# A change to a kernel

A Trainium2 kernel in raw Bass. Each change is traced through the code before it is run; then its result is given, and at the end why.

## The inputs

From the reference program:

~~~python
kernel_name = 'mk_conv_attn_hybrid_d2_conv_nchw128_r4_58730a'
~~~

The reference program's inputs, by name, type and shape:

~~~text
x: float32 [8, 32, 16, 16]
L0_conv_w_dw: float32 [16, 1, 5, 5]
L0_conv_ln_w: float32 [16]
L0_conv_w_off: float32 [3, 16]
L0_conv_wq: float32 [32, 32]
L0_conv_wk: float32 [32, 32]
L0_conv_wv: float32 [32, 32]
L0_conv_wo: float32 [32, 32]
L0_conv_rpe: float32 [4, 31, 31]
L1_ffn_gate_w: float32 [16, 32]
L1_ffn_gate_b: float32 [16]
L1_ffn_weight1: float32 [16, 33, 128]
L1_ffn_weight2: float32 [16, 129, 32]
~~~

## The kernel

This version passes the check below. Parts that the changes do not touch are left out, as marked.

~~~python
from contextlib import ExitStack
import numpy as np
import concourse.bass as bass
from concourse import mybir
F32 = mybir.dt.float32
BF16 = mybir.dt.bfloat16
U32 = mybir.dt.uint32
ALU = mybir.AluOpType
ACT = mybir.ActivationFunctionType
AX = mybir.AxisListType
P = 128
B, C = 8, 32
IMG = 16
M = IMG * IMG
NHALF = M // P
G = 2
GC = C // G
HG = 2
DH = C // (G * HG)
KS, STRIDE, PAD = 5, 4, 2
PADIMG = IMG + 2 * PAD
NK = IMG // STRIDE
N = NK * NK
RPE = 2 * IMG - 1
RPAD = RPE + 1
MAXSHIFT = 4
WIN = IMG + 1 + MAXSHIFT
NE, HID = 16, 128
E4 = P // C
EQ = NE // E4
TOPK = 8
NT = 2
B4 = B // NT
EPS = 1e-5
BUSY = {
# ... lines 36 to 39 left out
QK_SCALE = float(DH) ** -0.5
OFFSET = 1.0 / NK * 0.5 * (IMG - 1)
SCORE_BOUND = float(C)
TAKEN = -3e38
SQRT_SET, LN_EXP_SET, GELU_SET = 3, 6, 10
SHUT = 2.0 ** 40
def columns(*widths):
    places, at = {}, 0
    for name, width in widths:
        places[name] = (at, at + width)
        at += width
    return places, at
CONST_COLS, NCONST = columns(
# ... lines 53 to 57 left out
CONST_CUTS = (0, CONST_COLS["ident"][0], CONST_COLS["same_b4"][0], CONST_COLS["shut"][0], NCONST)
WEIGHT_COLS, NWEIGHT = columns(
    ("wq", G * C), ("dw", KS * KS), ("ln_w", 1), ("w_off", 3), ("wkvo", 3 * G * C), ("rpe", G * HG * RPAD),
    ("gate_w", NE), ("gate_b", 1), ("bias1", NE), ("bias2", C))
WEIGHT_CUT = WEIGHT_COLS["wkvo"][0]
def table_columns():
    half = 0.5 * (IMG - 1)
    at = half * ((0.5 / IMG * 2 - 1) - ((np.arange(NK) + 0.5) / NK * 2 - 1)) + IMG - 1
    least = np.floor(at - OFFSET).astype(int)
    assert (np.floor(at + OFFSET) - least).max() <= MAXSHIFT
    return least.tolist(), at - least
def shape_constants():
    c = np.zeros((P, NCONST), np.float32)
    def put(name, a):
        lo, hi = CONST_COLS[name]
        c[:, lo:hi] = np.broadcast_to(np.asarray(a, np.float64).reshape(len(a), -1), (P, hi - lo))
# ... lines 74 to 85 left out
    ref_y, ref_x = np.repeat(ref, NK), np.tile(ref, NK)
# ... lines 87 to 100 left out
def build(nc, x_in, consts_in, weights_in, w1_in, w2_in, out):
    with ExitStack() as ctx:
        def sb(name, shape, dt=F32):
            return ctx.enter_context(nc.sbuf_tensor(name, shape, dt))
        def sem(name):
            return ctx.enter_context(nc.semaphore(name))
        ps = ctx.enter_context(nc.psum_tensor("ps", [P, 8 * 512], F32))
        def bank(n, cols=512):
            return ps[:, 512 * n:512 * n + cols]
# ... lines 110 to 114 left out
        def const(name):
            lo, hi = CONST_COLS[name]
            return cst[:, lo:hi]
        def weight(name):
            lo, hi = WEIGHT_COLS[name]
            return wts[:, lo:hi]
        ident, same_b = const("ident"), const("same_b")
# ... lines 122 to 132 left out
        gate_blk = sb("gate_blk", [P, NT, NE, B])
# ... lines 134 to 186 left out
        ln_c = sb("ln_c", [P, NHALF, B, C])
        u = sb("u", [P, NHALF, B, C])
        ln_sq = sb("ln_sq", [P, NHALF, B, C + 1])
        ln_ss = sb("ln_ss", [P, NHALF, B])
        ln_log = sb("ln_log", [P, 2, NHALF, B])
        ln_rstd = sb("ln_rstd", [P, 2, NHALF, B])
        ones = sb("ones", [P, C])
        c_t = sb("c_t", [P, NT, M])
        x_conv = sb("x_conv", [P, NT, M])
        sum_c = sb("sum_c", [P, NT, M])
        u_sq = sb("u_sq", [P, NT, M])
        sum_sq = sb("sum_sq", [P, NT, M])
        sum_log = sb("sum_log", [P, NT, M])
        sum_rec = sb("sum_rec", [P, NT, M])
        o_t = sb("o_t", [P, NT, M])
        res_t = sb("res_t", [P, NT, M])
        t1 = sb("t1", [P, NHALF, B, C])
        t1_t = sb("t1_t", [P, NT, M])
        e_tok = sb("e_tok", [P, B, NHALF, M])
        ut = sb("ut", [P, NT, M])
# ... lines 207 to 225 left out
        t1t_ps = [bank(6 + h, NT * P).rearrange("p (t m) -> p t m", t=NT) for h in range(NHALF)]
        conv_ps = bank(0).rearrange("p (t m) -> p t m", t=NT)
        ct_ps = bank(1).rearrange("p (t m) -> p t m", t=NT)
        sum_ps = [bank(n, M) for n in (1, 7)]
        ot_ps = [bank(n, M) for n in (6, 0)]
        ss_ps = ps[:, 5 * 512 + M:5 * 512 + M + NHALF * B].rearrange("p (h b) -> p h b", h=NHALF)
        y_ps = [bank(n, M) for n in (1, 5)]
        qpad_ps = [bank(2 + g, PADIMG * PADIMG).rearrange("p (y x) -> p y x", y=PADIMG) for g in range(G)]
        q_ps = [qpad_ps[g][:, PAD:PAD + IMG, PAD:PAD + IMG] for g in range(G)]
        att_ps = [bank(2 + h, B * C) for h in range(NHALF)]
        raw_ps = bank(5, NHALF * P).rearrange("p (h e b) -> p h e b", h=NHALF, e=NE)
        g_ps = [bank(n, M) for n in (3, 2)]
        xs_ps = bank(4, G * P).rearrange("p (g n) -> p g n", g=G)
        kv_ps = [bank(n, G * P).rearrange("p (g n) -> p g n", g=G) for n in (5, 4)]
        vo_ps = bank(5).rearrange("p (g t j) -> p g t j", g=G, t=NT)
        voc_ps = bank(4).rearrange("p (g t j) -> p g t j", g=G, t=NT)
        u_ps = bank(4).rearrange("p (t h b c) -> p t h b c", t=NT, h=NHALF, b=B4)
        pickt_ps = [bank(n, P) for n in (4, 7)]
        recrow_ps = bank(2, P)[0:C]
        out2_ps = bank(7, C)
        pool_ps = ps[0:C, 4 * 512 + M:4 * 512 + M + P]
        cen_ps = bank(6, G * N)
        var_ps = bank(7, G * N)
        tx_ps = ps[:, 7 * 512 + 64:7 * 512 + 64 + G]
# ... lines 250 to 252 left out
        late_ps = ps[:, 1024:3072].rearrange("p (b h q) -> p b h q", b=B4, h=NHALF)
        def banks(pair, cols):
            return ps[:, 512 * pair[0]:512 * pair[0] + 1024].rearrange("p (b q) -> p b q", b=2)[:, :, 0:cols]
# ... lines 256 to 289 left out
        ln_c_ready, ln_sq_ready, ln_ss_ready, ln_log_ready, ln_rstd_ready = (
            sem("ln_c_ready"), sem("ln_sq_ready"), sem("ln_ss_ready"), sem("ln_log_ready"), sem("ln_rstd_ready"))
        t1_ready, t1_turned = sem("t1_ready"), sem("t1_turned")
        t1_copied = [sem(f"t1_copied{h}") for h in range(NHALF)]
        ones_set, c_turned, c_copied = sem("ones_set"), sem("c_turned"), sem("c_copied")
        conv_done, x_conv_ready = sem("conv_done"), sem("x_conv_ready")
        scores_done, exp_ready = sem("scores_done"), sem("exp_ready")
        sums_done, sum_c_ready, ot_done, ut_ready = sem("sums_done"), sem("sum_c_ready"), sem("ot_done"), sem("ut_ready")
        sum_sq_ready, u_sq_ready, ss_done = sem("sum_sq_ready"), sem("u_sq_ready"), sem("ss_done")
        sum_log_ready, sum_rec_ready = sem("sum_log_ready"), sem("sum_rec_ready")
        o_t_ready, res_ready = sem("o_t_ready"), sem("res_ready")
        u_turned, u_copied, raw_done, g_tok_ready = sem("u_turned"), sem("u_copied"), sem("raw_done"), sem("g_tok_ready")
# ... lines 302 to 309 left out
        def conv_view(g, i):
            rows = qpad_ps[g][:, STRIDE * i:STRIDE * i + KS, :]
            return bass.AP(tensor=rows.tensor, offset=rows.offset,
                           ap=[list(rows.ap[0]), [STRIDE, NK], [PADIMG, KS], [1, KS]])
        def hidden_diagonal():
            first = hidden_blk[:, :, 0, 0, :]
            return bass.AP(tensor=first.tensor, offset=first.offset,
                           ap=[list(first.ap[0]), [E4 * E4 * B, EQ], [E4 * B + B, E4], [1, B]])
        block = ctx.enter_context(nc.Block())
        def tap(engine, product, g, window, shift, weights, x0=0):
            return engine.tensor_tensor(
                product[:, g, :, :, x0:], window[:, :, x0 + shift:IMG + shift].rearrange("p (y h) x -> p h y x", h=HG),
                weights[:, g, x0:].unsqueeze(1).unsqueeze(1).to_broadcast([P, HG, IMG, IMG - x0]), ALU.mult)
        def centred_ps(h):
            return att_ps[h].rearrange("p (b c) -> p b c", b=B)
        def by_denominator(engine, h):
            return engine.tensor_tensor(d_prob[:, h], d_exp[:, h], d_rec[:, h].unsqueeze(2).to_broadcast([P, 32, N]),
                                        ALU.mult)
        @block.sync
        def _(sp):
            def load_const(n):
                cols = slice(CONST_CUTS[n], CONST_CUTS[n + 1])
                sp.dma_start(cst[:, cols], consts_in[:, cols]).then_inc(const_loaded[n], 16)
# ... lines 333 to 349 left out
            def link(ins):
                steps[0] += 1
                ins.then_inc(pool_step, 1)
                pool.wait_ge(pool_step, steps[0])
# ... lines 354 to 358 left out
            def blocks(dst, src, n_groups, width):
                return nc.gpsimd.tensor_tensor(
                    dst, src.unsqueeze(2).to_broadcast([P, n_groups, B, width]),
                    same_b.unsqueeze(1).unsqueeze(3).to_broadcast([P, n_groups, B, width]), ALU.mult)
# ... lines 363 to 417 left out
        def _(act):
            act.dma_start(x_sb[:, 1, :], x_in[1]).then_inc(x_loaded[1], 16)
            act.dma_start(wts[:, 0:WEIGHT_CUT], weights_in[:, 0:WEIGHT_CUT]).then_inc(weights_loaded[0], 16)
            def load_table(functions):
                nc.scalar.add_instruction(mybir.InstLoadActFuncSet(
                    name=nc.get_next_instruction_name(), act_func_set_id=functions, ins=[], outs=[]))
# ... lines 424 to 428 left out
            def copy_q(g):
                act.wait_ge(off_ready, g + 1)
                nc.scalar.activation(q_sb[:, g].rearrange("p (y x) -> p y x", y=IMG), q_ps[g],
                                     ACT.Copy).then_inc(q_copied, 1)
# ... lines 433 to 448 left out
            def distance(a, k, axis, place):
                act.wait_ge(points_ready, axis + 1)
                return nc.scalar.activation(a[:, k], points[:, axis], ACT.Abs, bias=const(place)[:, k:k + 1],
                                            scale=-1.0)
# ... lines 453 to 464 left out
            def copy_heads(w, ready):
                for hh in range(HG):
                    nc.scalar.activation(kv[:, w, :, :, hh], kv_ps[w].rearrange("p g (t j) -> p g t j", t=NT), ACT.Copy,
                                         scale=const("head")[:, hh:hh + 1]).then_inc(ready, 1)
# ... lines 469 to 474 left out
            act.wait_ge(d_sub_ready, 2)
            nc.scalar.activation(d_exp[:, 1], d_sub[:, 1], ACT.Exp).then_inc(d_exp_ready, 1)
            act.wait_ge(vo_done, 1)
            nc.scalar.activation(vo_c[:, :, :, :], voc_ps, ACT.Copy).then_inc(vo_copied, 1)
            for h in range(NHALF):
                act.wait_ge(prob_turned, h + 1)
                nc.scalar.activation(prob_t[:, h], pt_ps[:, h], ACT.Copy).then_inc(prob_copied, 1)
            act.wait_ge(vo_done, 2)
            nc.scalar.activation(vo[:, :, :, :], vo_ps, ACT.Copy).then_inc(vo_copied, 1)
            def inverse_root(h):
                act.wait_ge(ln_ss_ready, h + 1)
                nc.scalar.activation(ln_log[:, 0, h], ln_ss[:, h], ACT.Ln).then_inc(ln_log_ready, 1)
                act.wait_ge(ln_log_ready, h + 1)
                nc.scalar.activation(ln_rstd[:, 0, h], ln_log[:, 0, h], ACT.Exp, scale=-0.5).then_inc(ln_rstd_ready, 1)
            def square_centred(h):
                act.wait_ge(att_done, h + 1)
                nc.scalar.activation(ln_sq[:, h, :, 0:C], centred_ps(h), ACT.Square,
                                     scale=float(C) ** -0.5).then_inc(ln_sq_ready, 1)
            def keep_centred(h):
                nc.scalar.activation(ln_c[:, h], centred_ps(h), ACT.Copy).then_inc(ln_c_ready, 1)
            square_centred(0)
            keep_centred(0)
            square_centred(1)
            for h in range(NHALF):
                inverse_root(h)
            act.wait_ge(t1_turned, 1)
            nc.scalar.activation(t1_t[:, :, 0:P], t1t_ps[0], ACT.Copy).then_inc(t1_copied[0], 1)
            act.wait_ge(t1_ready, NHALF)
            keep_centred(1)
            def exponent(dst, scores):
                return nc.scalar.activation(dst, scores, ACT.Exp, bias=const("bound"))
            for h in range(NHALF):
                act.wait_ge(scores_done, h + 1)
                exponent(e_tok[:, 0:2, h], banks(first_banks[h], M)).then_inc(exp_ready, 1)
            act.wait_ge(scores_done, 3)
            exponent(e_tok[:, 2:4].rearrange("p b h q -> p b (h q)"), banks(second_banks, 512)).then_inc(exp_ready, 1)
            act.wait_ge(scores_done, 4)
            for h in range(NHALF):
                exponent(e_tok[:, B4:, h], late_ps[:, :, h]).then_inc(exp_ready, 1)
            def square_sums(t):
                act.wait_ge(sum_c_ready, t + 1)
                nc.scalar.activation(sum_sq[:, t], sum_ps[t], ACT.Square, scale=EPS ** 0.5).then_inc(sum_sq_ready, 1)
            def square_u(t):
                act.wait_ge(ut_ready, t + 1)
                nc.scalar.activation(u_sq[:, t], ut[:, t], ACT.Square).then_inc(u_sq_ready, 1)
            def log_sums(t):
                act.wait_ge(sum_c_ready, t + 1)
                nc.scalar.activation(sum_log[:, t], sum_ps[t], ACT.Ln).then_inc(sum_log_ready, 1)
            square_sums(0)
            square_u(0)
            square_sums(1)
            log_sums(0)
            square_u(1)
            act.wait_ge(ss_done, 1)
            nc.scalar.activation(ln_log[:, 1], ss_ps, ACT.Ln, scale=-1.0 / C).then_inc(ln_log_ready, 1)
            act.wait_ge(ln_log_ready, NHALF + 1)
            nc.scalar.activation(ln_rstd[:, 1], ln_log[:, 1], ACT.Exp, scale=-0.5).then_inc(ln_rstd_ready, 1)
            act.wait_ge(u_turned, 1)
            nc.scalar.activation(u[:, :, :, :].rearrange("p h (t b) c -> p t h b c", t=NT), u_ps, ACT.Copy).then_inc(
                u_copied, 1)
            log_sums(1)
            act.wait_ge(g_done, 2)
            act.wait_ge(g_low_ready, 1)
            nc.scalar.activation(g_exp[:, :], g_ps[1], ACT.Exp, bias=g_low[:, 0:1],
                                 accum_out=g_sum[:, 0:1]).then_inc(g_exp_ready, 1)
            act.wait_ge(sum_log_ready, NT)
            nc.scalar.activation(sum_rec[:, :, :], sum_log[:, :, :], ACT.Exp, scale=-1.0).then_inc(sum_rec_ready, 1)
            load_table(GELU_SET)
            act.wait_ge(hidden_zeroed, 1)
            act.wait_ge(hidden_done, 1)
            nc.scalar.activation(hidden_diagonal(), hid_ps, ACT.Gelu).then_inc(hidden_ready, 1)
            act.wait_ge(y_done, 2)
            nc.scalar.activation(y_sb[:, 1, :], y_ps[1], ACT.Copy).then_inc(act_step, 1)
            act.wait_ge(act_step, 1)
            act.dma_start(out[1], y_sb[:, 1, :]).then_inc(stored, 16)
        @block.tensor
        def _(pe):
            mm = nc.tensor.matmul
            def nx_rows(nx):
                return slice(nx * P // NK, (nx + 1) * P // NK)
            def keep_busy(wait, n_bank):
                for _ in range(BUSY[wait]):
                    mm(bank(n_bank, P), zeros[:, :], zeros[:, :], start=True, stop=True)
# ... lines 558 to 584 left out
            def offset(j, start=True):
                return mm(off_ps[j], weight("w_off")[:, j:j + 1].to_broadcast([P, P]), cols, start=start, stop=True)
# ... lines 587 to 616 left out
            def project(w):
                for g in range(G):
                    for gi in range(G):
                        last = mm(kv_ps[w][:, g], wblk[:, 1 + w, gi, g].rearrange("p b o -> p (b o)"), xs[:, gi],
                                  start=(gi == 0), stop=(gi == G - 1))
                return last
            def turn_on(part, g, h, start=False):
                for hh in range(HG):
                    last = mm(lg_ps[:, h, g, :, hh], part[:, g, hh, 8 * h:8 * h + 8].rearrange("p y x -> p (y x)"),
                              back_to_n[:, :].rearrange("p (t j) -> p t j", t=NT), start=(start and hh == 0),
                              stop=True, is_transpose=True, skip_group_check=True)
                return last
# ... lines 629 to 687 left out
            def convolve(t, g):
                return mm(conv_ps[:, t].rearrange("p (h m) -> p h m", h=NHALF), vo[:, g, t], prob_t[:, :, g, t],
                          start=(t == 0 and g == 0), stop=(g == G - 1), skip_group_check=True)
            def turn_c(h):
                pe.wait_ge(ln_c_ready, h + 1)
                for t in range(NT):
                    last = mm(ct_ps[:, t, h * P:(h + 1) * P], c_rows[:, h, P * t:P * t + P], ident,
                              start=(h == 0 and t == 0), stop=True, is_transpose=True, skip_group_check=True)
                return last
            def turn_t1(h):
                pe.wait_ge(t1_ready, h + 1)
                for t in range(NT):
                    last = nc.tensor.transpose(t1t_ps[h][:, t], t1_rows[:, h, P * t:P * t + P], ident)
                last.then_inc(t1_turned, 1)
# ... lines 702 to 711 left out
            def score(scores, b, h, start=True):
                rows = slice(C * (b % B4), C * (b % B4) + C)
                return mm(scores, t1_t[rows, b // B4, h * P:(h + 1) * P], t1_t[rows, b // B4, :], start=start,
                          stop=True, skip_group_check=True)
            def score_first(h):
                for b in range(2):
                    last = score(bank(first_banks[h][b], M), b, h)
                return last
            def score_second(h):
                for b in range(2, 4):
                    last = score(bank(second_banks[b - 2])[:, M * h:M * h + M], b, h, start=(h == 0))
                return last
            def attend(b, h):
                rows = slice(C * (b % B4), C * (b % B4) + C)
                return mm(ot_ps[b // B4][rows], t1[:, h, b], e_tok[:, b, h], start=(h == 0), stop=(h == NHALF - 1),
                          skip_group_check=True)
            def add_up(b, h):
                rows = slice(C * (b % B4), C * (b % B4) + C)
                return mm(sum_ps[b // B4][rows], ones[:, :], e_tok[:, b, h], start=(h == 0), stop=(h == NHALF - 1),
                          skip_group_check=True)
            def sum_squares(squares, t, start=False):
                for h in range(NHALF):
                    last = mm(ss_ps[:, h, B4 * t:B4 * t + B4], squares[:, t, h * P:(h + 1) * P], const("minus_b4"),
                              start=(start and h == 0), stop=True, skip_group_check=True)
                return last
            def turn_back(t):
                for h in range(NHALF):
                    last = mm(bank(4)[:, M * t + h * P:M * t + (h + 1) * P], ut[:, t, h * P:(h + 1) * P], ident,
                              start=(t == 0 and h == 0), stop=True, is_transpose=True, skip_group_check=True)
                return last
            def raw_logits(t):
                for h in range(NHALF):
                    last = mm(raw_ps[:, h].rearrange("p e b -> p (e b)"), ut[:, t, h * P:(h + 1) * P],
                              gate_blk[:, t].rearrange("p e b -> p (e b)"), start=False,
                              stop=(t == NT - 1), skip_group_check=True)
                return last
            for h in range(NHALF):
# ... lines 749 to 753 left out
            convolve(1, 1).then_inc(conv_done, 1)
            pe.wait_ge(ones_set, 1)
            pe.wait_ge(c_copied, NT)
            pe.wait_ge(exp_ready, 1)
            for b in range(2):
                add_up(b, 0)
            pe.wait_ge(exp_ready, NHALF)
            for h in range(NHALF):
                for b in range(B4, B):
                    last = score(late_ps[:, b - B4, h], b, h, start=(h == 0))
            last.then_inc(scores_done, 1)
            for b in range(2):
                add_up(b, 1)
            pe.wait_ge(exp_ready, NHALF + 1)
            for h in range(NHALF):
                for b in range(2, B4):
                    last = add_up(b, h)
            last.then_inc(sums_done, 1)
            for h in range(NHALF):
                for b in range(B4):
                    last = attend(b, h)
            last.then_inc(ot_done, 1)
            pe.wait_ge(x_conv_ready, 1)
            for h in range(NHALF):
                pe.wait_ge(exp_ready, NHALF + 1 + h + 1)
                for b in range(B4, B):
                    last = add_up(b, h)
                if h == NHALF - 1:
                    last.then_inc(sums_done, 1)
                for b in range(B4, B):
                    last = attend(b, h)
            last.then_inc(ot_done, 1)
            pe.wait_ge(sum_sq_ready, 1)
            sum_squares(sum_sq, 0, start=True)
            pe.wait_ge(u_sq_ready, 1)
            sum_squares(u_sq, 0)
            pe.wait_ge(sum_sq_ready, NT)
            sum_squares(sum_sq, 1)
            pe.wait_ge(gate_blk_ready, 1)
            raw_logits(0)
            pe.wait_ge(ut_ready, NT)
            raw_logits(1).then_inc(raw_done, 1)
            pe.wait_ge(u_sq_ready, NT)
            sum_squares(u_sq, 1).then_inc(ss_done, 1)
            def bias(n):
                mm(g_ps[n], ident, weight("gate_b").to_broadcast([P, M]), start=True, stop=False, skip_group_check=True)
            def turn_logits(n, h):
                pe.wait_ge(g_tok_ready, h + 1)
                return mm(g_ps[n][:, h * P:(h + 1) * P], g_tok[:, h].rearrange("p e b -> p (e b)"), ident, start=False,
                          stop=(h == NHALF - 1), is_transpose=True, skip_group_check=True)
            bias(0)
            turn_back(0)
            turn_back(1).then_inc(u_turned, 1)
            turn_logits(0, 0)
            turn_logits(0, 1).then_inc(g_done, 1)
            bias(1)
            turn_logits(1, 0)
            turn_logits(1, 1).then_inc(g_done, 1)
            keep_busy("g_low_ready", 5)
            pe.wait_ge(g_low_ready, 2)
            mm(hid_ps.rearrange("p q e b -> p (q e) b"), ident, weight("bias1").unsqueeze(2).to_broadcast([P, NE, B]),
               start=True, stop=False, skip_group_check=True)
            keep_busy("chosen_ready", 5)
            for h in range(NHALF):
                pe.wait_ge(chosen_ready, h + 1)
                nc.tensor.transpose(pickt_ps[h], chosen[:, h * P:(h + 1) * P], ident).then_inc(picked_turned, 1)
            pe.wait_ge(g_rec_ready, 1)
            mm(recrow_ps, g_rec[:, 0:1].to_broadcast([P, C]), ident, start=True, stop=True).then_inc(rec_spread, 1)
            for h in range(NHALF):
                pe.wait_ge(u_copied, 1)
                pe.wait_ge(picked_copied, h + 1)
                for b in range(B):
# ... lines 826 to 854 left out
        def _(dve):
            steps = [0]
            def link(ins):
                steps[0] += 1
                ins.then_inc(dve_step, 1)
                dve.wait_ge(dve_step, steps[0])
# ... lines 861 to 910 left out
            def shifted(g, width, mask, by):
                return nc.vector.copy_predicated(
                    row_ps[g][:, :, 0:width], mask.bitcast(U32).unsqueeze(2).to_broadcast([P, IMG * HG, width]),
                    row_ps[g][:, :, by:by + width])
# ... lines 915 to 947 left out
            def by_token(a):
                return a.unsqueeze(2).to_broadcast([P, B, C])
            dve.wait_ge(eps_set, 1)
            for h in range(NHALF):
                dve.wait_ge(ln_sq_ready, h + 1)
                reduce(ln_ss[:, h], ln_sq[:, h], AX.X, ALU.add).then_inc(ln_ss_ready, 1)
            dve.wait_ge(ln_c_ready, 1)
            for h in range(NHALF):
                dve.wait_ge(ln_rstd_ready, h + 1)
                tt(t1[:, h], centred_ps(h) if h else ln_c[:, h], by_token(ln_rstd[:, 0, h]),
                   ALU.mult).then_inc(t1_ready, 1)
            dve.wait_ge(t1_turned, 2)
            nc.vector.tensor_copy(t1_t[:, :, P:], t1t_ps[1]).then_inc(t1_copied[1], 1)
            dve.wait_ge(c_turned, 1)
            for t in range(NT):
                nc.vector.tensor_copy(c_t[:, t], ct_ps[:, t]).then_inc(c_copied, 1)
            dve.wait_ge(conv_done, 1)
            dve.wait_ge(x_nat_loaded, 16 * B)
            tt(x_conv[:, :, :], conv_ps, x_nat[:, :, :], ALU.add).then_inc(x_conv_ready, 1)
            for t in range(NT):
                dve.wait_ge(c_copied, t + 1)
                dve.wait_ge(sums_done, t + 1)
                tt(sum_c[:, t], sum_ps[t], c_t[:, t], ALU.mult).then_inc(sum_c_ready, 1)
                dve.wait_ge(sum_c_ready, t + 1)
                dve.wait_ge(ot_done, t + 1)
                tt(ut[:, t], ot_ps[t], sum_c[:, t], ALU.add).then_inc(ut_ready, 1)
            dve.wait_ge(raw_done, 1)
            dve.wait_ge(ln_rstd_ready, NHALF + 1)
            for h in range(NHALF):
                tt(g_tok[:, h], raw_ps[:, h], ln_rstd[:, 1, h].unsqueeze(1).to_broadcast([P, NE, B]),
                   ALU.mult).then_inc(g_tok_ready, 1)
            dve.wait_ge(g_done, 1)
            link(nc.vector.max(top[:, :], g_ps[0]))
            ts(g_low[:, :], top[:, 0:1], -1.0, None, ALU.mult).then_inc(g_low_ready, 1)
            nc.vector.match_replace(rest[:, :], top[:, :], g_ps[0], TAKEN).then_inc(g_low_ready, 1)
            dve.wait_ge(g_low_ready, 2)
            dve.wait_ge(g_exp_ready, 1)
            for h in range(NHALF):
                tokens = slice(P * h, P * h + P)
                stt(out=chosen[:, tokens], in0=rest[:, tokens], scalar=0.5 * TAKEN, in1=g_exp[:, tokens],
                    op0=ALU.is_le, op1=ALU.mult).then_inc(chosen_ready, 1)
                if h == 0:
                    nc.vector.reciprocal(g_rec[:, :], g_sum[:, :]).then_inc(g_rec_ready, 1)
            for h in range(NHALF):
                dve.wait_ge(picked_turned, h + 1)
                tt(picked_t[:, h].rearrange("p (e b) -> p e b", b=B), pickt_ps[h].rearrange("p (e b) -> p e b", b=B),
                   ln_rstd[:, 1, h].unsqueeze(1).to_broadcast([P, NE, B]), ALU.mult).then_inc(picked_copied, 1)
            dve.wait_ge(g_rec_ready, 1)
            dve.wait_ge(const_loaded[2], 16)
            ts(row_rec[:, :], const("row_b"), g_rec[:, 0:1], None, ALU.mult)
            dve.wait_ge(rec_spread, 1)
            link(nc.vector.tensor_copy(rec_row[:, :], recrow_ps))
            def divide(t):
                dve.wait_ge(sum_rec_ready, 1)
                return tt(o_t[:, t], ot_ps[t], sum_rec[:, t], ALU.mult).then_inc(o_t_ready, 1)
            divide(0)
            dve.wait_ge(pooled_zeroed, 1)
            dve.wait_ge(pooled_done, 1)
            for e in range(E4):
                tt(pooled[C * e:C * e + C, :, e, :],
                   pool_ps.rearrange("p (b q e) -> p e q b", q=EQ, e=E4)[:, e],
                   rec_row[:, :].rearrange("p (q e b) -> p e q b", q=EQ, e=E4)[:, e],
                   ALU.mult).then_inc(pooled_ready, 1)
            divide(1)
            dve.wait_ge(x_conv_ready, 1)
            for n, t in enumerate((1, 0)):
                dve.wait_ge(o_t_ready, NT if t else 1)
                tt(res_t[:, t], o_t[:, t], x_conv[:, t], ALU.add).then_inc(res_ready, 1)
            dve.wait_ge(out2_done, 1)
            for t in range(NT):
                batches = slice(B4 * t, B4 * t + B4)
                tt(out2_blk[:, batches], out2_ps.unsqueeze(1).to_broadcast([P, B4, C]),
                   row_rec[:, batches].unsqueeze(2).to_broadcast([P, B4, C]), ALU.mult).then_inc(out2_ready, 1)
            dve.wait_ge(y_done, 1)
            dve.wait_ge(res_ready, NT)
            tt(y_sb[:, 0, :], y_ps[0], res_t[:, 0], ALU.add).then_inc(y_ready, 1)
def kernel(x, L0_conv_w_dw, L0_conv_ln_w, L0_conv_w_off, L0_conv_wq, L0_conv_wk, L0_conv_wv, L0_conv_wo, L0_conv_rpe,
           L1_ffn_gate_w, L1_ffn_gate_b, L1_ffn_weight1, L1_ffn_weight2):
# ... lines 1026 to 1029 left out
    def put(name, a):
        lo, hi = WEIGHT_COLS[name]
        a = np.asarray(a).reshape(len(a), -1)
        w[:, lo:hi] = np.tile(a, (P // len(a), 1))
# ... lines 1034 to 1055 left out
    args = [nc.dram_tensor(name, a.shape, mybir.dt.from_np(a.dtype), kind="ExternalInput").ap()
            for name, a in arrays.items()]
    y = nc.dram_tensor("y", (NT, P, M), F32, kind="ExternalOutput").ap()
# ... lines 1059 to 1062 left out
~~~

## The check

Each version is built for the chip and then run in the instruction-level simulator with its race detector on. The run must end, and the outputs must be finite and agree with the reference within bounds. A version can fail by a data race, a semaphore race, a deadlock, NaN or inf, wrong values, a read of memory that it has not written, or a refusal by the build. The simulator fills memory that was never written with NaN and refuses most reads of bytes that still belong to an earlier tile.

## Change 1, to the kernel above

~~~diff
--- before.py
+++ after.py
@@ -187,10 +187,11 @@
         ln_c = sb("ln_c", [P, NHALF, B, C])
         u = sb("u", [P, NHALF, B, C])
         ln_sq = sb("ln_sq", [P, NHALF, B, C + 1])
-        ln_ss = sb("ln_ss", [P, NHALF, B])
+        ln_ss = sb("ln_ss", [P, 2, NHALF, B])
         ln_log = sb("ln_log", [P, 2, NHALF, B])
         ln_rstd = sb("ln_rstd", [P, 2, NHALF, B])
         ones = sb("ones", [P, C])
+        e_fold = sb("e_fold", [P, B4, M])
         c_t = sb("c_t", [P, NT, M])
         x_conv = sb("x_conv", [P, NT, M])
         sum_c = sb("sum_c", [P, NT, M])
@@ -226,24 +227,26 @@
         t1t_ps = [bank(6 + h, NT * P).rearrange("p (t m) -> p t m", t=NT) for h in range(NHALF)]
         conv_ps = bank(0).rearrange("p (t m) -> p t m", t=NT)
         ct_ps = bank(1).rearrange("p (t m) -> p t m", t=NT)
-        sum_ps = [bank(n, M) for n in (1, 7)]
-        ot_ps = [bank(n, M) for n in (6, 0)]
-        ss_ps = ps[:, 5 * 512 + M:5 * 512 + M + NHALF * B].rearrange("p (h b) -> p h b", h=NHALF)
+        early_sum_ps = bank(1, M)
+        early_ot_ps = ps[:, 512 + M:1024]
+        late_sums_ps = ps[:, 6 * 512:8 * 512].rearrange("p (q m) -> p q m", q=NHALF)[:, :, 0:P]
+        late_ot_ps = [ps[:, 512 * n + M:512 * n + M + P] for n in (6, 0)]
+        sq_ps = [bank(n, M) for n in (4, 2)]
         y_ps = [bank(n, M) for n in (1, 5)]
         qpad_ps = [bank(2 + g, PADIMG * PADIMG).rearrange("p (y x) -> p y x", y=PADIMG) for g in range(G)]
         q_ps = [qpad_ps[g][:, PAD:PAD + IMG, PAD:PAD + IMG] for g in range(G)]
         att_ps = [bank(2 + h, B * C) for h in range(NHALF)]
         raw_ps = bank(5, NHALF * P).rearrange("p (h e b) -> p h e b", h=NHALF, e=NE)
-        g_ps = [bank(n, M) for n in (3, 2)]
+        g_ps = [bank(n, M) for n in (3, 4)]
         xs_ps = bank(4, G * P).rearrange("p (g n) -> p g n", g=G)
         kv_ps = [bank(n, G * P).rearrange("p (g n) -> p g n", g=G) for n in (5, 4)]
         vo_ps = bank(5).rearrange("p (g t j) -> p g t j", g=G, t=NT)
         voc_ps = bank(4).rearrange("p (g t j) -> p g t j", g=G, t=NT)
-        u_ps = bank(4).rearrange("p (t h b c) -> p t h b c", t=NT, h=NHALF, b=B4)
-        pickt_ps = [bank(n, P) for n in (4, 7)]
-        recrow_ps = bank(2, P)[0:C]
+        u_ps = bank(2).rearrange("p (t h b c) -> p t h b c", t=NT, h=NHALF, b=B4)
+        pickt_ps = [bank(n, P) for n in (5, 7)]
+        recrow_ps = bank(6, P)[0:C]
         out2_ps = bank(7, C)
-        pool_ps = ps[0:C, 4 * 512 + M:4 * 512 + M + P]
+        pool_ps = bank(4, P)[0:C]
         cen_ps = bank(6, G * N)
         var_ps = bank(7, G * N)
         tx_ps = ps[:, 7 * 512 + 64:7 * 512 + 64 + G]
@@ -295,7 +298,8 @@
         conv_done, x_conv_ready = sem("conv_done"), sem("x_conv_ready")
         scores_done, exp_ready = sem("scores_done"), sem("exp_ready")
         sums_done, sum_c_ready, ot_done, ut_ready = sem("sums_done"), sem("sum_c_ready"), sem("ot_done"), sem("ut_ready")
-        sum_sq_ready, u_sq_ready, ss_done = sem("sum_sq_ready"), sem("u_sq_ready"), sem("ss_done")
+        folded_ready, u_sq_late_ready = sem("folded_ready"), sem("u_sq_late_ready")
+        sum_sq_ready, u_sq_ready, sq_turned = sem("sum_sq_ready"), sem("u_sq_ready"), sem("sq_turned")
         sum_log_ready, sum_rec_ready = sem("sum_log_ready"), sem("sum_rec_ready")
         o_t_ready, res_ready = sem("o_t_ready"), sem("res_ready")
         u_turned, u_copied, raw_done, g_tok_ready = sem("u_turned"), sem("u_copied"), sem("raw_done"), sem("g_tok_ready")
@@ -481,11 +485,12 @@
                 nc.scalar.activation(prob_t[:, h], pt_ps[:, h], ACT.Copy).then_inc(prob_copied, 1)
             act.wait_ge(vo_done, 2)
             nc.scalar.activation(vo[:, :, :, :], vo_ps, ACT.Copy).then_inc(vo_copied, 1)
-            def inverse_root(h):
-                act.wait_ge(ln_ss_ready, h + 1)
-                nc.scalar.activation(ln_log[:, 0, h], ln_ss[:, h], ACT.Ln).then_inc(ln_log_ready, 1)
-                act.wait_ge(ln_log_ready, h + 1)
-                nc.scalar.activation(ln_rstd[:, 0, h], ln_log[:, 0, h], ACT.Exp, scale=-0.5).then_inc(ln_rstd_ready, 1)
+            def inverse_root(k, h):
+                act.wait_ge(ln_ss_ready, NHALF * k + h + 1)
+                nc.scalar.activation(ln_log[:, k, h], ln_ss[:, k, h], ACT.Ln,
+                                     scale=1.0 / C if k else 1.0).then_inc(ln_log_ready, 1)
+                act.wait_ge(ln_log_ready, NHALF * k + h + 1)
+                nc.scalar.activation(ln_rstd[:, k, h], ln_log[:, k, h], ACT.Exp, scale=-0.5).then_inc(ln_rstd_ready, 1)
             def square_centred(h):
                 act.wait_ge(att_done, h + 1)
                 nc.scalar.activation(ln_sq[:, h, :, 0:C], centred_ps(h), ACT.Square,
@@ -496,7 +501,7 @@
             keep_centred(0)
             square_centred(1)
             for h in range(NHALF):
-                inverse_root(h)
+                inverse_root(0, h)
             act.wait_ge(t1_turned, 1)
             nc.scalar.activation(t1_t[:, :, 0:P], t1t_ps[0], ACT.Copy).then_inc(t1_copied[0], 1)
             act.wait_ge(t1_ready, NHALF)
@@ -509,34 +514,32 @@
             act.wait_ge(scores_done, 3)
             exponent(e_tok[:, 2:4].rearrange("p b h q -> p b (h q)"), banks(second_banks, 512)).then_inc(exp_ready, 1)
             act.wait_ge(scores_done, 4)
-            for h in range(NHALF):
-                exponent(e_tok[:, B4:, h], late_ps[:, :, h]).then_inc(exp_ready, 1)
-            def square_sums(t):
-                act.wait_ge(sum_c_ready, t + 1)
-                nc.scalar.activation(sum_sq[:, t], sum_ps[t], ACT.Square, scale=EPS ** 0.5).then_inc(sum_sq_ready, 1)
-            def square_u(t):
-                act.wait_ge(ut_ready, t + 1)
-                nc.scalar.activation(u_sq[:, t], ut[:, t], ACT.Square).then_inc(u_sq_ready, 1)
-            def log_sums(t):
-                act.wait_ge(sum_c_ready, t + 1)
-                nc.scalar.activation(sum_log[:, t], sum_ps[t], ACT.Ln).then_inc(sum_log_ready, 1)
-            square_sums(0)
-            square_u(0)
-            square_sums(1)
-            log_sums(0)
-            square_u(1)
-            act.wait_ge(ss_done, 1)
-            nc.scalar.activation(ln_log[:, 1], ss_ps, ACT.Ln, scale=-1.0 / C).then_inc(ln_log_ready, 1)
-            act.wait_ge(ln_log_ready, NHALF + 1)
-            nc.scalar.activation(ln_rstd[:, 1], ln_log[:, 1], ACT.Exp, scale=-0.5).then_inc(ln_rstd_ready, 1)
-            act.wait_ge(u_turned, 1)
-            nc.scalar.activation(u[:, :, :, :].rearrange("p h (t b) c -> p t h b c", t=NT), u_ps, ACT.Copy).then_inc(
-                u_copied, 1)
-            log_sums(1)
+            exponent(e_tok[:, B4:, 0], late_ps[:, :, 0]).then_inc(exp_ready, 1)
+            for q in range(NHALF):
+                queries = slice(P * q, P * q + P)
+                exponent(e_tok[:, B4:, 1, queries], late_ps[:, :, 1, queries]).then_inc(exp_ready, 1)
+            def square(dst, src, scale=1.0):
+                return nc.scalar.activation(dst, src, ACT.Square, scale=scale)
+            act.wait_ge(ut_ready, 1)
+            square(sum_sq[:, 0], early_sum_ps, EPS ** 0.5).then_inc(sum_sq_ready, 1)
+            square(u_sq[:, 0], ut[:, 0]).then_inc(u_sq_ready, 1)
+            act.wait_ge(ut_ready, 2)
+            square(u_sq[:, 1, 0:P], ut[:, 1, 0:P]).then_inc(u_sq_ready, 1)
+            act.wait_ge(sum_c_ready, 3)
+            square(sum_sq[:, 1].rearrange("p (q m) -> p q m", q=NHALF), late_sums_ps, EPS ** 0.5).then_inc(
+                sum_sq_ready, 1)
+            for h in range(NHALF):
+                inverse_root(1, h)
+            nc.scalar.activation(sum_log[:, 0], early_sum_ps, ACT.Ln).then_inc(sum_log_ready, 1)
+            nc.scalar.activation(sum_log[:, 1].rearrange("p (q m) -> p q m", q=NHALF), late_sums_ps, ACT.Ln).then_inc(
+                sum_log_ready, 1)
             act.wait_ge(g_done, 2)
             act.wait_ge(g_low_ready, 1)
             nc.scalar.activation(g_exp[:, :], g_ps[1], ACT.Exp, bias=g_low[:, 0:1],
                                  accum_out=g_sum[:, 0:1]).then_inc(g_exp_ready, 1)
+            act.wait_ge(u_turned, 1)
+            nc.scalar.activation(u[:, :, :, :].rearrange("p h (t b) c -> p t h b c", t=NT), u_ps, ACT.Copy).then_inc(
+                u_copied, 1)
             act.wait_ge(sum_log_ready, NT)
             nc.scalar.activation(sum_rec[:, :, :], sum_log[:, :, :], ACT.Exp, scale=-1.0).then_inc(sum_rec_ready, 1)
             load_table(GELU_SET)
@@ -721,28 +724,24 @@
                 for b in range(2, 4):
                     last = score(bank(second_banks[b - 2])[:, M * h:M * h + M], b, h, start=(h == 0))
                 return last
-            def attend(b, h):
-                rows = slice(C * (b % B4), C * (b % B4) + C)
-                return mm(ot_ps[b // B4][rows], t1[:, h, b], e_tok[:, b, h], start=(h == 0), stop=(h == NHALF - 1),
+            def attend(out, b, h, queries, start, stop):
+                return mm(out[C * (b % B4):C * (b % B4) + C], t1[:, h, b], e_tok[:, b, h, queries], start=start, stop=stop,
                           skip_group_check=True)
-            def add_up(b, h):
-                rows = slice(C * (b % B4), C * (b % B4) + C)
-                return mm(sum_ps[b // B4][rows], ones[:, :], e_tok[:, b, h], start=(h == 0), stop=(h == NHALF - 1),
+            def add_up(out, b, e, start, stop):
+                return mm(out[C * (b % B4):C * (b % B4) + C], ones[:, :], e, start=start, stop=stop,
                           skip_group_check=True)
-            def sum_squares(squares, t, start=False):
-                for h in range(NHALF):
-                    last = mm(ss_ps[:, h, B4 * t:B4 * t + B4], squares[:, t, h * P:(h + 1) * P], const("minus_b4"),
-                              start=(start and h == 0), stop=True, skip_group_check=True)
-                return last
+            def turn_squares(squares, t, h, start=False):
+                return mm(sq_ps[h][:, P * t:P * t + P], squares[:, t, h * P:(h + 1) * P], ident, start=start, stop=True,
+                          is_transpose=True, skip_group_check=True)
             def turn_back(t):
                 for h in range(NHALF):
-                    last = mm(bank(4)[:, M * t + h * P:M * t + (h + 1) * P], ut[:, t, h * P:(h + 1) * P], ident,
+                    last = mm(bank(2)[:, M * t + h * P:M * t + (h + 1) * P], ut[:, t, h * P:(h + 1) * P], ident,
                               start=(t == 0 and h == 0), stop=True, is_transpose=True, skip_group_check=True)
                 return last
             def raw_logits(t):
                 for h in range(NHALF):
                     last = mm(raw_ps[:, h].rearrange("p e b -> p (e b)"), ut[:, t, h * P:(h + 1) * P],
-                              gate_blk[:, t].rearrange("p e b -> p (e b)"), start=False,
+                              gate_blk[:, t].rearrange("p e b -> p (e b)"), start=(t == 0 and h == 0),
                               stop=(t == NT - 1), skip_group_check=True)
                 return last
             for h in range(NHALF):
@@ -754,47 +753,52 @@
             convolve(1, 1).then_inc(conv_done, 1)
             pe.wait_ge(ones_set, 1)
             pe.wait_ge(c_copied, NT)
-            pe.wait_ge(exp_ready, 1)
-            for b in range(2):
-                add_up(b, 0)
             pe.wait_ge(exp_ready, NHALF)
             for h in range(NHALF):
                 for b in range(B4, B):
                     last = score(late_ps[:, b - B4, h], b, h, start=(h == 0))
             last.then_inc(scores_done, 1)
-            for b in range(2):
-                add_up(b, 1)
             pe.wait_ge(exp_ready, NHALF + 1)
             for h in range(NHALF):
-                for b in range(2, B4):
-                    last = add_up(b, h)
+                for b in range(B4):
+                    last = attend(early_ot_ps, b, h, slice(0, M), start=(h == 0), stop=(h == 1))
+            last.then_inc(ot_done, 1)
+            pe.wait_ge(folded_ready, 2)
+            for b in range(B4):
+                last = add_up(early_sum_ps, b, e_fold[:, b], start=False, stop=True)
             last.then_inc(sums_done, 1)
-            for h in range(NHALF):
-                for b in range(B4):
-                    last = attend(b, h)
-            last.then_inc(ot_done, 1)
             pe.wait_ge(x_conv_ready, 1)
-            for h in range(NHALF):
-                pe.wait_ge(exp_ready, NHALF + 1 + h + 1)
+            pe.wait_ge(exp_ready, NHALF + 2)
+            for q in range(NHALF):
+                queries = slice(P * q, P * q + P)
                 for b in range(B4, B):
-                    last = add_up(b, h)
-                if h == NHALF - 1:
-                    last.then_inc(sums_done, 1)
+                    add_up(late_sums_ps[:, q], b, e_tok[:, b, 0, queries], start=True, stop=False)
                 for b in range(B4, B):
-                    last = attend(b, h)
-            last.then_inc(ot_done, 1)
-            pe.wait_ge(sum_sq_ready, 1)
-            sum_squares(sum_sq, 0, start=True)
+                    attend(late_ot_ps[q], b, 0, queries, start=(q == 1), stop=False)
+            for q in range(NHALF):
+                queries = slice(P * q, P * q + P)
+                pe.wait_ge(exp_ready, NHALF + 2 + q + 1)
+                for b in range(B4, B):
+                    last = add_up(late_sums_ps[:, q], b, e_tok[:, b, 1, queries], start=False, stop=True)
+                last.then_inc(sums_done, 1)
+                for b in range(B4, B):
+                    last = attend(late_ot_ps[q], b, 1, queries, start=False, stop=True)
+                last.then_inc(ot_done, 1)
             pe.wait_ge(u_sq_ready, 1)
-            sum_squares(u_sq, 0)
-            pe.wait_ge(sum_sq_ready, NT)
-            sum_squares(sum_sq, 1)
+            for h in range(NHALF):
+                turn_squares(sum_sq, 0, h, start=True)
+                turn_squares(u_sq, 0, h)
             pe.wait_ge(gate_blk_ready, 1)
             raw_logits(0)
-            pe.wait_ge(ut_ready, NT)
+            pe.wait_ge(sum_sq_ready, 2)
+            turn_squares(sum_sq, 1, 0)
+            pe.wait_ge(u_sq_ready, 2)
+            turn_squares(u_sq, 1, 0).then_inc(sq_turned, 1)
+            turn_squares(sum_sq, 1, 1)
+            pe.wait_ge(u_sq_late_ready, 1)
+            turn_squares(u_sq, 1, 1).then_inc(sq_turned, 1)
+            pe.wait_ge(ut_ready, 3)
             raw_logits(1).then_inc(raw_done, 1)
-            pe.wait_ge(u_sq_ready, NT)
-            sum_squares(u_sq, 1).then_inc(ss_done, 1)
             def bias(n):
                 mm(g_ps[n], ident, weight("gate_b").to_broadcast([P, M]), start=True, stop=False, skip_group_check=True)
             def turn_logits(n, h):
@@ -802,13 +806,13 @@
                 return mm(g_ps[n][:, h * P:(h + 1) * P], g_tok[:, h].rearrange("p e b -> p (e b)"), ident, start=False,
                           stop=(h == NHALF - 1), is_transpose=True, skip_group_check=True)
             bias(0)
-            turn_back(0)
-            turn_back(1).then_inc(u_turned, 1)
             turn_logits(0, 0)
             turn_logits(0, 1).then_inc(g_done, 1)
             bias(1)
             turn_logits(1, 0)
             turn_logits(1, 1).then_inc(g_done, 1)
+            turn_back(0)
+            turn_back(1).then_inc(u_turned, 1)
             keep_busy("g_low_ready", 5)
             pe.wait_ge(g_low_ready, 2)
             mm(hid_ps.rearrange("p q e b -> p (q e) b"), ident, weight("bias1").unsqueeze(2).to_broadcast([P, NE, B]),
@@ -950,7 +954,7 @@
             dve.wait_ge(eps_set, 1)
             for h in range(NHALF):
                 dve.wait_ge(ln_sq_ready, h + 1)
-                reduce(ln_ss[:, h], ln_sq[:, h], AX.X, ALU.add).then_inc(ln_ss_ready, 1)
+                reduce(ln_ss[:, 0, h], ln_sq[:, h], AX.X, ALU.add).then_inc(ln_ss_ready, 1)
             dve.wait_ge(ln_c_ready, 1)
             for h in range(NHALF):
                 dve.wait_ge(ln_rstd_ready, h + 1)
@@ -964,16 +968,32 @@
             dve.wait_ge(conv_done, 1)
             dve.wait_ge(x_nat_loaded, 16 * B)
             tt(x_conv[:, :, :], conv_ps, x_nat[:, :, :], ALU.add).then_inc(x_conv_ready, 1)
-            for t in range(NT):
-                dve.wait_ge(c_copied, t + 1)
-                dve.wait_ge(sums_done, t + 1)
-                tt(sum_c[:, t], sum_ps[t], c_t[:, t], ALU.mult).then_inc(sum_c_ready, 1)
-                dve.wait_ge(sum_c_ready, t + 1)
-                dve.wait_ge(ot_done, t + 1)
-                tt(ut[:, t], ot_ps[t], sum_c[:, t], ALU.add).then_inc(ut_ready, 1)
+            for n in range(2):
+                images = slice(2 * n, 2 * n + 2)
+                dve.wait_ge(exp_ready, NHALF + n)
+                tt(e_fold[:, images], e_tok[:, images, 0], e_tok[:, images, 1], ALU.add).then_inc(folded_ready, 1)
+            dve.wait_ge(c_copied, NT)
+            dve.wait_ge(sums_done, 1)
+            link(tt(sum_c[:, 0], early_sum_ps, c_t[:, 0], ALU.mult))
+            dve.wait_ge(ot_done, 1)
+            tt(ut[:, 0], early_ot_ps, sum_c[:, 0], ALU.add).then_inc(ut_ready, 1)
+            for q in range(NHALF):
+                queries = slice(P * q, P * q + P)
+                dve.wait_ge(sums_done, 2 + q)
+                if q == 0:
+                    dve.wait_ge(ot_done, 2)
+                tt(sum_c[:, 1, queries], late_sums_ps[:, q], c_t[:, 1, queries], ALU.mult).then_inc(sum_c_ready, q + 1)
+                dve.wait_ge(sum_c_ready, 1 + 2 * q)
+                dve.wait_ge(ot_done, 2 + q)
+                tt(ut[:, 1, queries], late_ot_ps[q], sum_c[:, 1, queries], ALU.add).then_inc(ut_ready, 1)
+            dve.wait_ge(ut_ready, 3)
+            tt(u_sq[:, 1, P:], ut[:, 1, P:], ut[:, 1, P:], ALU.mult).then_inc(u_sq_late_ready, 1)
+            for h in range(NHALF):
+                dve.wait_ge(sq_turned, h + 1)
+                reduce(ln_ss[:, 1, h], sq_ps[h].rearrange("p (b c) -> p b c", b=B), AX.X, ALU.add).then_inc(ln_ss_ready, 1)
             dve.wait_ge(raw_done, 1)
-            dve.wait_ge(ln_rstd_ready, NHALF + 1)
-            for h in range(NHALF):
+            for h in range(NHALF):
+                dve.wait_ge(ln_rstd_ready, NHALF + h + 1)
                 tt(g_tok[:, h], raw_ps[:, h], ln_rstd[:, 1, h].unsqueeze(1).to_broadcast([P, NE, B]),
                    ALU.mult).then_inc(g_tok_ready, 1)
             dve.wait_ge(g_done, 1)
@@ -997,10 +1017,10 @@
             ts(row_rec[:, :], const("row_b"), g_rec[:, 0:1], None, ALU.mult)
             dve.wait_ge(rec_spread, 1)
             link(nc.vector.tensor_copy(rec_row[:, :], recrow_ps))
-            def divide(t):
+            def divide(out, attended, sums_inverse):
                 dve.wait_ge(sum_rec_ready, 1)
-                return tt(o_t[:, t], ot_ps[t], sum_rec[:, t], ALU.mult).then_inc(o_t_ready, 1)
-            divide(0)
+                return tt(out, attended, sums_inverse, ALU.mult).then_inc(o_t_ready, 1)
+            divide(o_t[:, 0], early_ot_ps, sum_rec[:, 0])
             dve.wait_ge(pooled_zeroed, 1)
             dve.wait_ge(pooled_done, 1)
             for e in range(E4):
@@ -1008,10 +1028,12 @@
                    pool_ps.rearrange("p (b q e) -> p e q b", q=EQ, e=E4)[:, e],
                    rec_row[:, :].rearrange("p (q e b) -> p e q b", q=EQ, e=E4)[:, e],
                    ALU.mult).then_inc(pooled_ready, 1)
-            divide(1)
+            for q in range(NHALF):
+                queries = slice(P * q, P * q + P)
+                divide(o_t[:, 1, queries], late_ot_ps[q], sum_rec[:, 1, queries])
             dve.wait_ge(x_conv_ready, 1)
             for n, t in enumerate((1, 0)):
-                dve.wait_ge(o_t_ready, NT if t else 1)
+                dve.wait_ge(o_t_ready, 1 + NHALF if t else 1)
                 tt(res_t[:, t], o_t[:, t], x_conv[:, t], ALU.add).then_inc(res_ready, 1)
             dve.wait_ge(out2_done, 1)
             for t in range(NT):
~~~

### Trace

1. Diff, hunk by hunk.
   - SBUF: `ln_ss` becomes `[P, 2, NHALF, B]`. `e_fold` `[P, B4, M]` is new, 4 KiB per partition.
   - PSUM: `early_sum_ps` is bank 1 columns 0-255 and `early_ot_ps` bank 1 columns 256-511. `late_sums_ps` is columns 0-127 of banks 6 and 7; `late_ot_ps` is columns 256-383 of banks 6 and 0. `sq_ps` takes banks 4 and 2, `g_ps[1]` bank 4, `u_ps` bank 2, `pickt_ps[0]` bank 5, `recrow_ps` bank 6, `pool_ps` bank 4.
   - Semaphores: `folded_ready`, `u_sq_late_ready` and `sq_turned` arrive; `ss_done` goes.
   - ACT: `inverse_root(k, h)`, split late exponents, squares, Ln and u copy reordered.
   - PE: attend before folded sums, late queries in two halves, transposed squares, `turn_back` after the logits.
   - DVE: folds, per-half `ut`, late square, reduces, three divides.

2. `exp_ready` count: two first exponents give 2, the second-bank one 3, late h=0 gives 4, and `for q` gives 5 and 6. DVE folds at `NHALF + n`: 2 covers images 0,1 in both halves, 3 covers images 2,3. PE waits 3 for early attends, 4 for late h=0, then 5 and 6. Each e_tok slice is written before its reader. ACT's `scores_done` 4 comes from late scores that PE issues after `exp_ready` 2, before it needs any fold, so there is no cycle.

3. Does the early group keep its accumulation bits? `attend(early_ot_ps, b, 0, ..., start=(h == 0))` starts once for each b, and b=0..3 occupy rows 0, 32, 64 and 96, one quadrant each. The Trainium skill's PSUM page says a start clears bits over the 2 KiB bank on written quadrants only. h=1 adds. The sum then uses `start=False` on columns 0-255, whose bits are clear, and overwrites with one matmul per b. The folded operand already holds both halves. Earlier contents of bank 1, `ct_ps`, are covered by `pe.wait_ge(c_copied, NT)`.

4. Late groups, q=0: sums start bank 6, then attend with `start=(q == 1)` false overwrites columns 256-383. q=1: sums start bank 7 and attend starts bank 0. h=1 accumulates all four. No later start hits bank 6 before this finishes. Bank 0 held `conv_ps`, guarded by `pe.wait_ge(x_conv_ready, 1)`. Old scores were consumed by `exp_ready` 4; `first_banks` and `second_banks` are left out, but every exponent over them is counted by 3.

5. Bank overlap between engines. DVE reads bank 1 after `sums_done` 1 and `ot_done` 1; ACT reads it only after `ut_ready` 1, when DVE has finished there. For q=0, `if q == 0: dve.wait_ge(ot_done, 2)` keeps DVE out of bank 6 while PE still attends in it. For q=1, sums sit in bank 7 while attends go to bank 0. ACT's `late_sums_ps` read waits `ut_ready` 2, so DVE's bank 6 `late_ot` read for `ut` is over, and `sum_c_ready` 3, so bank 7 is free as well. DVE's remaining read for `ut` is in bank 0.

6. `then_inc(sum_c_ready, q + 1)` looks like a count error: increments are 1 then 2, total 1 then 3. DVE waits `1 + 2 * q`, which is 1 and 3; ACT waits 3. The numbers agree. Is an increment of 2 on an engine instruction legal? The skill's overview states that compute semaphores increment by 1. No printed line shows that the builder refuses 2, so this remains a small open risk rather than a finding.

7. PE reads `sum_sq[:, 0]` after `pe.wait_ge(u_sq_ready, 1)` only. ACT writes `sum_sq[:, 0]` in the preceding instruction. The skill gives ScalarE as a strict FIFO, and the second square's increment fires on its completion; both stream through one pipeline, with the larger-indexed result last. The page does not spell out write visibility here, so a little doubt stays. For t=1 the waits are explicit: `sum_sq_ready` 2, `u_sq_ready` 2 for queries 0-127, and `u_sq_late_ready` 1 for 128-255, which DVE writes after `ut_ready` 3.

8. Do the transposed squares add? The skill says only 1- and 2-byte transposes never accumulate; these are fp32. In bank 4, t=0 starts, `u_sq` adds, and t=1 columns 128-255 have clear bits, so `sum_sq` overwrites and `u_sq` adds. Bank 2 does likewise. The 256 columns split as `(b c)` with b=8; the reduce gives 8 values per token. The sum of eps·sum² over 32 equal rows, scaled 1/C, is eps·sum², matching the former negative-weight form. DVE reads bank 4 at `sq_turned` 1 while PE writes bank 2, then bank 2 at 2.

9. Removing the old ss start from bank 5 leaves `raw_ps` needing its own: `start=(t == 0 and h == 0)` covers all four quadrants, h=1 overwrites clear bits, t=1 adds. `ln_ss_ready` reaches 3 and 4, `ln_log_ready` 3 and 4, `ln_rstd_ready` 3 and 4; DVE's g_tok waits `NHALF + h + 1`. That chain closes.

10. Bank reuse: `bias(1)` into bank 4 and `turn_back` into bank 2 follow `turn_logits(0, 1)`, which waits `g_tok_ready` 2, after both DVE reduces. `keep_busy(..., 5)` also follows that, so the raw reads are finished. ACT's g_exp (bank 4) and u copy (bank 2) precede `pool_ps`, gated by `u_copied`. `pickt_ps[1]` and `recrow_ps` in banks 7 and 6 follow g_exp through `chosen_ready` and `g_rec_ready`, and ACT's Ln reads are earlier in its FIFO. `recrow` clears bits in bank 6, not the `late_ot` data, which needs no more adding.

11. Final divides: `o_t_ready` reaches 3, matching `1 + NHALF`, and `sum_log_ready` reaches 2. `y_ps[0]` shares bank 1 with `early_ot_ps`; `out2_ready` follows res, which waits the divides. The y matmuls, `hid_ps` and further `keep_busy` banks are left out, so nothing is claimed there.

12. New DVE operands take at most one PSUM tensor; fold and square operands share quadrants. SBUF growth is about 4 KiB and the total cannot be formed from the printed lines.

13. Weighing: no certain fault was found. The riskiest access is DVE's bank 6 read against PE's attends, closed by `dve.wait_ge(ot_done, 2)`. Residual risks are the increment of 2, the transitive ACT ordering and the unseen bank users. The forecast is a pass.

Verdict before the run: it passes the check (chance of passing: 80 in 100).

### Result

The version passed the check. It also gave the right result on a Trainium2 chip.

## Why change 1 passed

A near version failed with a data race:

~~~text
PsumBankConflict: PSUM bank conflict (core 0): DVE READ(ps) and the earlier PE WRITE(ps) both use PSUM bank 6, partitions 0-31, and nothing orders them: the earlier instruction is PE instruction #314 and engine DVE is only synchronized with PE instructions through #313.
Prior Instruction I-635 :  PE Matmult out=[dt.float32@ps_set+3328:[[4096, 32], [1, 128]]] in=[dt.float32@e_tok_set+2304:[[4096, 128], [1, 128]], dt.float32@t1_set+384:[[512, 128], [1, 32]]] start_tensor_calc=False stop_tensor_calc=True tile_size=(128, 32) tile_position=(0, 0) 
[cut]
~~~

From that version to this one:

~~~diff
--- before.py
+++ after.py
@@ -245,5 +245,5 @@
         u_ps = bank(2).rearrange("p (t h b c) -> p t h b c", t=NT, h=NHALF, b=B4)
         pickt_ps = [bank(n, P) for n in (5, 7)]
-        recrow_ps = bank(2, P)[0:C]
+        recrow_ps = bank(6, P)[0:C]
         out2_ps = bank(7, C)
         pool_ps = bank(4, P)[0:C]
@@ -532,4 +532,6 @@
                 inverse_root(1, h)
             nc.scalar.activation(sum_log[:, 0], early_sum_ps, ACT.Ln).then_inc(sum_log_ready, 1)
+            nc.scalar.activation(sum_log[:, 1].rearrange("p (q m) -> p q m", q=NHALF), late_sums_ps, ACT.Ln).then_inc(
+                sum_log_ready, 1)
             act.wait_ge(g_done, 2)
             act.wait_ge(g_low_ready, 1)
@@ -539,6 +541,4 @@
             nc.scalar.activation(u[:, :, :, :].rearrange("p h (t b) c -> p t h b c", t=NT), u_ps, ACT.Copy).then_inc(
                 u_copied, 1)
-            nc.scalar.activation(sum_log[:, 1].rearrange("p (q m) -> p q m", q=NHALF), late_sums_ps, ACT.Ln).then_inc(
-                sum_log_ready, 1)
             act.wait_ge(sum_log_ready, NT)
             nc.scalar.activation(sum_rec[:, :, :], sum_log[:, :, :], ACT.Exp, scale=-1.0).then_inc(sum_rec_ready, 1)
@@ -981,4 +981,6 @@
                 queries = slice(P * q, P * q + P)
                 dve.wait_ge(sums_done, 2 + q)
+                if q == 0:
+                    dve.wait_ge(ot_done, 2)
                 tt(sum_c[:, 1, queries], late_sums_ps[:, q], c_t[:, 1, queries], ALU.mult).then_inc(sum_c_ready, q + 1)
                 dve.wait_ge(sum_c_ready, 1 + 2 * q)
~~~

The place most likely to break is bank 6. It holds both `late_sums_ps[:, 0]` (columns 0-127) and `late_ot_ps[0]` (columns 256-383). For q=0, PE increments `sums_done` on the last `add_up` and then goes on writing bank 6 with `attend(late_ot_ps[q], b, 1, ...)`. A DVE read released by `sums_done` 2 alone would meet those writes.

The near version did. Its PE write at `ps_set+3328` is 6·512+256, which is `late_ot_ps[0]`. `e_tok_set+2304` is b=4, h=1, queries 0-127, and `start_tensor_calc=False stop_tensor_calc=True` fits the h=1 attend. DVE was synchronized only through #313, likely the last `add_up`; the message does not print the DVE instruction, which is likely the q=0 `sum_c` product.

The lines added in the last hunk, `if q == 0:` and `dve.wait_ge(ot_done, 2)`, hold DVE until the last q=0 attend has completed. q=1 needs no such wait: its sums lie in bank 7 and its attends in bank 0.

The rule is in the Trainium skill's PSUM page and in the message: two engines must be ordered per bank and quadrant, even at disjoint columns. The near version on a chip is not run; by that page it could collide there.

The trace in hindsight. The outcome and cause were right. Step 5 decided it, with `dve.wait_ge(ot_done, 2)`, and step 13 named the same access as the riskiest. Step 5 overstates one point: at `ut_ready` 1 DVE has not finished with bank 1, since the first divide reads `early_ot_ps` again; that read waits `sum_rec_ready`, which follows ACT's Ln reads, so no conflict arises. The recounts agree: `exp_ready` ends at 6, `sum_c_ready` goes 1 then 3, `ln_rstd_ready` ends at 4 and `o_t_ready` at 3. The result settles two doubts: the builder accepts the increment of 2 from step 6, and the simulator accepts step 7's wait on `u_sq_ready` alone for `sum_sq[:, 0]`; the chip run also gave the right values. Steps 4 and 11 touch left-out lines (`first_banks`, the y matmuls) and say so.

To carry over. When a change packs two accumulators into one PSUM bank and PE goes on to the second without waiting for the reader of the first, check that this reader waits for the last matmul into the second on the same quadrants, since a semaphore raised after the first group leaves the second still being written.
